# A change to a kernel

A Trainium2 kernel in raw Bass. Each change is traced through the code before it is run; then its result is given, and at the end why.

## The inputs

From the reference program:

~~~python
kernel_name = 'mk_cond_resid_d2_seqx_r8_a81c6f'
~~~

The reference program's inputs, by name, type and shape:

~~~text
x: float32 [128, 32, 128]
cond_8: float32 [128, 8]
L0_cond_skill_gate: float32 [8, 128, 512]
L0_cond_skill_up: float32 [8, 128, 512]
L0_cond_skill_down: float32 [8, 512, 128]
L0_cond_shared_gate: float32 [128, 512]
L0_cond_shared_up: float32 [128, 512]
L0_cond_shared_down: float32 [512, 128]
L1_cond_W_base: float32 [128, 128]
L1_cond_b_base: float32 [128]
L1_cond_As: float32 [8, 16, 128]
L1_cond_Bs: float32 [8, 128, 16]
~~~

## The kernel

This version passes the check below. Parts that the changes do not touch are left out, as marked.

~~~python
from contextlib import ExitStack
import numpy as np
import concourse.bass as bass
from concourse import mybir
P = 128
B, S, H, I = 128, 32, 128, 512
E, K = 8, 2
R, LORA_SCALE = 16, 2.0
NUM_MOE_LAYERS = 12
T = 16
N = T * S
TILES = B // T
HALF = E - 1
RT, RH, RN = 16, 8, 9
# ... lines 15 to 18 left out
END = NINE + RN
SLOTS = END + END % 2
W = RT * S
NB = I // P
FIRST = 3
SH = FIRST + UNITS
# ... lines 25 to 27 left out
GU = 2 * I
WC = GU + NB * H
NC = 3
WARM = 10
MARK = 5
# ... lines 33 to 56 left out
def moe_lora_kernel(nc, xT, cond, condT, skill_w, shared_w, lora_w, bias, const, outT):
    f32, f32r = mybir.dt.float32, mybir.dt.float32r
    i32, u32 = mybir.dt.int32, mybir.dt.uint32
    ALU, ACT, AX = mybir.AluOpType, mybir.ActivationFunctionType, mybir.AxisListType
    ENG = mybir.EngineType
    ds = bass.ds
    with ExitStack() as ctx:
        def sb(name, shape, dt=f32):
            return ctx.enter_context(nc.sbuf_tensor(name, shape, dt))
        def bank(name):
            return ctx.enter_context(nc.psum_tensor(name, [P, N], f32))
        def sem(name):
            return ctx.enter_context(nc.semaphore(name))
        acc = sb("acc", [P, B * S])
        x_hl = sb("x_hl", [P, 2, B * S], f32r)
# ... lines 72 to 75 left out
        sh_hi = sb("sh_hi", [P, WC], f32r)
        sh_lo = sb("sh_lo", [P, WC], f32r)
# ... lines 78 to 80 left out
        a_hi = [sb(f"a_hi{j}", [P, N], f32r) for j in range(NB)]
        a_lo = [sb(f"a_lo{j}", [P, N], f32r) for j in range(NB)]
# ... lines 83 to 92 left out
        pair, out_sb = ([w[:, i * N:(i + 1) * N] for i in range(3)] for w in w_raw)
        PAIRS, OUTS = len(pair), len(out_sb)
        const_sb = sb("const_sb", [P, C_END])
        logits = sb("logits", [P, E])
# ... lines 97 to 103 stand in the diff
        top_f = sb("top_f", [P, K])
        hot = sb("hot", [P, K, E])
        chosen = sb("chosen", [P, E])
        topsum = sb("topsum", [P, 2])
        wn = sb("wn", [P, 3, K])
        w_rep = sb("w_rep", [P, 2, K, P], f32r)
# ... lines 110 to 113 left out
        counts = sb("counts", [P, E])
        largest = sb("largest", [P, 1])
        big = sb("big", [P, E])
        first_rows = sb("first_rows", [P, E])
        put_nine = sb("put_nine", [P, E])
        odd = sb("odd", [P, E])
        before = sb("before", [P, 2, E, E])
# ... lines 121 to 133 left out
        w_slot = sb("w_slot", [P, SLOTS])
        expert_i = sb("expert_i", [1, 32], i32)
        slot_i = sb("slot_i", [1, SLOTS], i32)
        pos_i = sb("pos_i", [1, B, K], i32)
        G = [bank("G0"), bank("G1")]
        U = [bank("U0"), bank("U1")]
# ... lines 140 to 149 stand in the diff
        lora_in, bias_in, cond_er_in = sem("lora_in"), sem("bias_in"), sem("cond_er_in")
        raw_in = [sem("raw0_in"), sem("raw1_in")]
        negmax_ready, exp_done = sem("negmax_ready"), sem("exp_done")
        chosen_ready, counts_done = sem("chosen_ready"), sem("counts_done")
        weights_ready, w_rep_done, rep_ready = sem("weights_ready"), sem("w_rep_done"), sem("rep_ready")
        expert_ready, slots_ready = sem("expert_ready"), sem("slots_ready")
        tables_done, tables_ready = sem("tables_done"), sem("tables_ready")
        sh_hi_done, sh_lo_done = sem("sh_hi_done"), [sem(f"sh_lo{k}_done") for k in range(NC)]
        x_hi_done, x0_lo_done, x_lo_done = sem("x_hi_done"), sem("x0_lo_done"), sem("x_lo_done")
        lora_ready, lora_hi_done, lora_split = sem("lora_ready"), sem("lora_hi_done"), sem("lora_split")
        whi_done, gate_up_lo_done = sem("whi_done"), sem("gate_up_lo_done")
        full_down_lo_done, half_down_lo_done = sem("full_down_lo_done"), sem("half_down_lo_done")
        full_gathered, half_gathered = sem("full_gathered"), sem("half_gathered")
        gate_done, up_done, down_done = sem("gate_done"), sem("up_done"), sem("down_done")
        gelu_done, mul_done = sem("gelu_done"), sem("mul_done")
        ahi_done, alo_done = sem("ahi_done"), sem("alo_done")
        y_done = sem("y_done")
        pair_done, pairs_added = sem("pair_done"), sem("pairs_added")
        zhi_done, zlo_done = sem("zhi_done"), sem("zlo_done")
        h_done, hw_done = sem("h_done"), sem("hw_done")
        hhi_done, hlo_done = sem("hhi_done"), sem("hlo_done")
        o_done, out_ready = sem("o_done"), sem("out_ready")
        stored = [sem(f"stored{i}") for i in range(OUTS)]
        dve_step = sem("dve_step")
        warm_ready, pos_ready = sem("warm_ready"), sem("pos_ready")
# ... lines 175 to 204 left out
        def first_slot(v, kind):
            if kind == "h":
                return half(v - FIRST) * RH + FULL * RT
            if kind == "m":
                return (v - FIRST - 1) * RH
# ... lines 210 to 220 stand in the diff
            sp.dma_start(acc[:, 0:N], xT[:, 0:N]).then_inc(x0_in, 16)
            sp.dma_start(const_sb[:, 0:C_EARLY], const[:, 0:C_EARLY]).then_inc(const_in, 16)
            load_shared(1)
            load_shared(2)
            for t in range(1, TILES):
                sp.dma_start(acc[:, t * N:(t + 1) * N], xT[:, t * N:(t + 1) * N]).then_inc(x_in[t - 1], 16)
            sp.dma_start(const_sb[:, C_EARLY:], const[:, C_EARLY:]).then_inc(const_rest_in, 16)
            def fetch(v, par, before=None):
                e = sp.value_load(expert_i[0:1, ds(v - FIRST, 1)], min_val=0, max_val=E - 1)
                if before == "h":
                    sp.wait_ge(half_down_lo_done, number(v - 2, before))
                elif before is not None:
                    sp.wait_ge(full_down_lo_done, number(v - 2, before))
                sp.dma_start(w_raw[par][:], skill_w[ds(e, 1)].rearrange("e p c -> p (e c)")
                             ).then_inc(raw_in[par], 16)
            sp.wait_ge(expert_ready, 1)
            fetch(FIRST, 0)
            sp.wait_ge(sh_hi_done, NC)
            for k in range(NC):
                sp.wait_ge(sh_lo_done[k], 1)
# ... lines 241 to 254 left out
            for t in range(TILES - 1):
                sp.wait_ge(out_ready, t + 1)
                sp.dma_start(outT[:, t * N:(t + 1) * N], out_sb[t % OUTS]).then_inc(stored[t % OUTS], 16)
            t = TILES - 1
            for part in range(2):
                c = halves_of[part]
                sp.wait_ge(out_ready, t + 1 + part)
                sp.dma_start(outT[:, t * N:(t + 1) * N][:, c], out_sb[t % OUTS][:, c]).then_inc(stored[t % OUTS], 16)
            for i in range(OUTS):
                sp.wait_ge(stored[i], 16 * (len(range(i, TILES, OUTS)) + (i == t % OUTS)))
        @block.tensor
        def _(pe):
            def product(out, lhs, rhs, start, stop):
                pe.matmul(out, lhs[0], rhs[0], start=start, stop=False)
                pe.matmul(out, lhs[0], rhs[1], start=False, stop=False)
                return pe.matmul(out, lhs[1], rhs[0], start=False, stop=stop)
            def down(v, par, kind, ring, j, w):
                if j == 0:
                    if not (isinstance(v, int) and v < 2):
# ... lines 274 to 283 stand in the diff
                    b = blocks * j + i
                    c = slice(GU + b * H, GU + (b + 1) * H)
                    a = (ring + j) % NB
                    last = product(D[par][:, 0:n], (w[0][:, c], w[1][:, c]),
                                   (a_hi[a][:, i * n:(i + 1) * n], a_lo[a][:, i * n:(i + 1) * n]),
# ... lines 289 to 303 stand in the diff
                if this != "s":
                    r = v - FIRST
                    x = xg_half if this == "h" else xg[buf]
                    rhs = (x[:, 0, 0:n], x[:, 1, 0:n])
                    pe.wait_ge(half_gathered if this == "h" else full_gathered, number(v, this))
                else:
# ... lines 310 to 343 stand in the diff
                        if k == j:
                            f(*args)
            lora = [(lora_hi[:, k * P:(k + 1) * P], lora_lo[:, k * P:(k + 1) * P]) for k in range(3)]
            def lora_in_products(t):
# ... lines 348 to 351 left out
                product(HB[:], lora[0], z, True, True).then_inc(h_done, 1)
# ... lines 353 to 355 left out
            def lora_out_product(t):
                pe.wait_ge(hlo_done, t + 1)
                product(OB[:], lora[2], (h_hi[:], h_lo[:]), False, True).then_inc(o_done, 1)
            pe.wait_ge(warm_ready, 1)
            for _ in range(WARM):
                pe.matmul(OB[:, 0:P], g[3][:, 0:P], g[3][:, 0:P], start=True, stop=True)
            def count_products():
                pe.wait_ge(const_in, 16)
                pe.wait_ge(chosen_ready, 1)
                pe.matmul(HB[:, 0:E], const_sb[:, C_TRI:C_ONE], chosen[:], start=True, stop=True)
                pe.matmul(HB[:, E:2 * E], const_sb[:, C_ONE:C_STEP], chosen[:], start=True, stop=True
                          ).then_inc(counts_done, 1)
            def table_products():
                pe.wait_ge(slots_ready, 1)
                pe.wait_ge(rep_ready, 1)
                for k in range(K):
                    for part in range(2):
                        pe.matmul(OB[:, 0:SLOTS], w_rep[:, part, k, :], at_slot[:, k, :],
                                  start=k + part == 0, stop=k + part == K)
                for k in range(K):
                    pe.matmul(HB[:, 0:SLOTS], b_rep[:], at_slot[:, k, :], start=k == 0, stop=k == K - 1)
                for k in range(K):
# ... lines 378 to 390 stand in the diff
                unit(v + 1, 0, "h", "m", 2)
                unit(v + 2, 1, "m", "h", 0, buf=1)
                unit(v + 3, 0, "h", "m", 0)
            unit(LATE - 1, 1, "m", "h", 2, buf=0)
# ... lines 395 to 410 left out
            for part, p in enumerate(halves_of):
                pe.wait_ge(alo_done, first_step(SH + 4, "s") + NB + part)
                last = product(D[1][:, p], (sh_hi[:, c], sh_lo[:, c]), (a_hi[1][:, p], a_lo[1][:, p]),
                               False, part == 1)
            last.then_inc(down_done, 1)
            lora_out_product(6)
            z_last = acc[:, cols(7)]
            for part, p in enumerate(halves_of):
                pe.wait_ge(y_done, ALL + part)
                pe.matmul(G[part][:, p], lora_raw[:, 0:P], z_last[:, p], start=True, stop=True).then_inc(h_done, 1)
            for part, p in enumerate(halves_of):
                pe.matmul(U[part][:, p], lora_raw[:, P:2 * P], z_last[:, p], start=True, stop=False)
                pe.wait_ge(hw_done, 8 + part)
                pe.matmul(U[part][:, p], lora_raw[:, 2 * P:3 * P], h_last[:, p], start=False, stop=True
                          ).then_inc(o_done, 1)
# ... lines 426 to 445 stand in the diff
                c = slice(k * CH, (k + 1) * CH)
                act.activation(w_hi[par][:, c], w_raw[par][:, c], ACT.Copy).then_inc(whi_done, 1)
# ... lines 448 to 455 stand in the diff
                    first = isinstance(v, int) and q < 2
                    act.wait_ge(gate_done, q + 1)
                    if not (isinstance(v, int) and q < NB):
                        act.wait_ge(alo_done, q - NB + 1)
                    w = width(this)
                    act.activation(g[(ring + j) % NB][:, 0:w], G[j % 2][:, 0:w], ACT.Gelu_apprx_tanh
                                   ).then_inc(gelu_done, 1)
                    if not (early or j == caught_up):
                        high_part(q - 1, (ring + j - 1) % NB, w if j else width(before))
                    for k, on, chunk in splits(this) if nxt else ():
                        if k == j:
                            split_weights(v + on, (par + on) % 2, chunk)
                    for k, f, args in between:
                        if k == j:
# ... lines 470 to 475 stand in the diff
                    act.wait_ge(y_done, t + UNITS + 1)
                if t > 1:
                    act.wait_ge(h_done, t - 1)
                    act.wait_ge(o_done, t - 1)
                act.activation(z_hi[t % 2][:], acc[:, cols(t)], ACT.Copy).then_inc(zhi_done, 1)
            def split_h(t):
# ... lines 482 to 484 left out
                act.activation(h_hi[:], HB[:], ACT.Copy).then_inc(hhi_done, 1)
# ... lines 486 to 490 left out
                               ).then_inc(out_ready, 1)
            def tables():
                act.wait_ge(tables_done, 1)
                act.activation(slot_i[:], HB[0:1, 0:SLOTS], ACT.Copy, scale=float(S))
# ... lines 495 to 503 stand in the diff
                unit(v + 1, 0, "h", ring=2, nxt=True)
                unit(v + 2, 1, "m", ring=0, nxt=True)
                unit(v + 3, 0, "h", ring=0, nxt=True)
            unit(LATE - 1, 1, "m", nxt=True)
# ... lines 508 to 511 left out
            def split_lora():
                act.wait_ge(lora_ready, 1)
                act.activation(lora_hi[:], lora_raw[:], ACT.Copy).then_inc(lora_hi_done, 1)
# ... lines 515 to 521 left out
            last = first_step(SH + 4, "s")
# ... lines 523 to 539 left out
            for part, p in enumerate(halves_of):
                act.wait_ge(mul_done, last + NB + part)
                act.activation(a_hi[1][:, p], g[1][:, p], ACT.Copy).then_inc(ahi_done, 1)
            output(6, OB)
            act.wait_ge(stored[7 % OUTS], 16 * (7 // OUTS))
            for part, p in enumerate(halves_of):
                act.wait_ge(o_done, 8 + part)
# ... lines 547 to 549 left out
        def _(dve):
            count = [0]
            def step(instruction):
                count[0] += 1
                instruction.then_inc(dve_step, 1)
                return count[0]
            def seen(n):
                dve.wait_ge(dve_step, n)
            dve.memset(g[3][:], 1.0).then_inc(warm_ready, 1)
# ... lines 559 to 574 stand in the diff
                dve.tensor_tensor(sh_lo[:, c], w_raw[1][:, c], sh_hi[:, c].bitcast(f32), ALU.subtract
                                  ).then_inc(sh_lo_done[k], 1)
            def split_x(t, done):
                dve.wait_ge(x_hi_done, t + 1)
# ... lines 579 to 630 stand in the diff
            def number_fulls():
                seen(count[0])
                seen(step(dve.tensor_tensor(
                    before[:, 1], tri, fulls[:].unsqueeze(1).to_broadcast([P, E, E]), ALU.mult)))
# ... lines 635 to 637 left out
            def compare_units():
# ... lines 639 to 649 left out
            def name_experts():
                seen(count[0])
                seen(step(dve.tensor_tensor(
                    past[:, 0:UNITS - 1, E - 1:], own[:, 0:UNITS - 1],
                    owner[0:1, :].unsqueeze(1).to_broadcast((1, UNITS - 1, E)), ALU.mult)))
# ... lines 655 to 660 stand in the diff
                seen(step(dve.tensor_tensor(moved[:], in_half[:], apart, ALU.mult)))
                seen(step(dve.tensor_tensor(place, at_full, moved[:], ALU.add)))
                seen(step(dve.tensor_tensor(place, place, put_nine[:], ALU.add)))
# ... lines 664 to 670 stand in the diff
            def split_weights(v, par, k):
                dve.wait_ge(whi_done, NC * (v - FIRST) + k + 1)
                c = slice(k * CH, (k + 1) * CH)
                dve.tensor_tensor(w_lo[par][:, c], w_raw[par][:, c], w_hi[par][:, c].bitcast(f32),
                                  ALU.subtract).then_inc(full_down_lo_done if k == 2 else gate_up_lo_done, 1)
# ... lines 676 to 682 stand in the diff
                early = isinstance(v, int) and v < FIRST
                for j in range(steps_of(this)):
                    q = first_step(v, this) + j
                    a = (ring + j) % NB
# ... lines 687 to 693 stand in the diff
                    for k, f, args in between:
                        if k == j:
                            f(*args)
                    if early:
                        low_part(q, a)
            def finish_routed(v, par, kind):
                m, slot = rows(kind), first_slot(v, kind)
                dve.wait_ge(down_done, v + 1)
                dve.tensor_tensor(y[:, ds(slot * S, m * S)].rearrange("p (b s) -> p b s", s=S),
                                  D[par][:, 0:m * S].rearrange("p (b s) -> p b s", s=S),
                                  w_slot[:, ds(slot, m)].unsqueeze(2).to_broadcast([P, m, S]),
                                  ALU.mult).then_inc(y_done, 1)
            def finish_shared(v, par, t, added=0):
# ... lines 707 to 709 left out
                dve.tensor_tensor(acc[:, cols(t)], D[par][:], acc[:, cols(t)], ALU.add).then_inc(y_done, 1)
            def add_pairs(t, finished=0):
# ... lines 712 to 714 left out
                dve.tensor_tensor(acc[:, cols(t)], acc[:, cols(t)], pair[t % PAIRS], ALU.add).then_inc(pairs_added, 1)
# ... lines 716 to 719 left out
            def weigh_h(t, h_bank, out):
                dve.wait_ge(h_done, t + 1)
                dve.tensor_tensor(out.rearrange("p (b s) -> p b s", s=S),
                                  h_bank[:].rearrange("p (b s) -> p b s", s=S),
                                  cond_er[:, ds(t * T, T)].unsqueeze(2).to_broadcast([P, T, S]),
                                  ALU.mult).then_inc(hw_done, 1)
            def split_h(t):
                dve.wait_ge(hhi_done, t + 1)
                dve.tensor_tensor(h_lo[:], HB[:], h_hi[:].bitcast(f32), ALU.subtract).then_inc(hlo_done, 1)
            def split_steps(v, par, this, nxt):
                return [(k, split_weights, (v + on, (par + on) % 2, chunk))
                        for k, on, chunk in splits(this) if not (nxt == "h" and on == 1 and chunk == 2)]
            def mixed(v, ring, nxt="h"):
                unit(v, 1, "m", ring, split_steps(v, 1, "m", nxt) + [(3, finish_routed, (v - 1, 0, "h"))])
            def half_unit(v, ring):
# ... lines 735 to 743 stand in the diff
            unit(2, 1, ring=0, between=split_steps(2, 1, "s", "h") + [(1, slot_weights_copied, ()),
                                                                      (2, finish_shared, (1, 0, 1))])
            unit(FIRST, 0, "h", 0, split_steps(FIRST, 0, "h", "m") + [(1, finish_shared, (2, 1, 2))], caught_up=0)
            seen(weighed[0])
            with dve.Fori(FIRST + 1, LATE - 4, 4) as v:
                mixed(v, 2)
                half_unit(v + 1, 2)
                mixed(v + 2, 0)
                half_unit(v + 3, 0)
            mixed(LATE - 1, 2, "f")
# ... lines 754 to 762 left out
            def scale_cond():
                dve.wait_ge(cond_er_in, 16 * R)
                dve.tensor_scalar(cond_er[:], cond_er[:], LORA_SCALE, None, ALU.mult).then_inc(dve_step, 1)
# ... lines 766 to 784 left out
            last = first_step(SH + 4, "s")
# ... lines 786 to 808 left out
            for part, p in enumerate(halves_of):
                dve.wait_ge(ahi_done, last + NB + part)
                dve.tensor_tensor(a_lo[1][:, p], g[1][:, p], a_hi[1][:, p].bitcast(f32), ALU.subtract
                                  ).then_inc(alo_done, 1)
# ... lines 813 to 815 left out
            for p in halves_of:
                dve.tensor_tensor(z_last[:, p], D[1][:, p], z_last[:, p], ALU.add).then_inc(y_done, 1)
            for part, p in enumerate(halves_of):
                rows_of = cond_er[:, ds(7 * T + part * T // 2, T // 2)].unsqueeze(2).to_broadcast([P, T // 2, S])
                dve.wait_ge(h_done, 8 + part)
# ... lines 821 to 824 left out
        def _(pool):
            pool.wait_ge(const_in, 16)
            pool.tensor_copy(b_rep[:], const_sb[:, C_B:C_B + 1].to_broadcast([P, P]))
            def split_shared(k):
                c = slice(k * CH, (k + 1) * CH)
                pool.wait_ge(sh_hi_done, k + 1)
                pool.tensor_tensor(sh_lo[:, c], w_raw[1][:, c], sh_hi[:, c].bitcast(f32), ALU.subtract
# ... lines 832 to 842 stand in the diff
                pool.tensor_tensor(x_hl[:, 1, c], acc[:, c], x_hl[:, 0, c].bitcast(f32), ALU.subtract
                                   ).then_inc(x_lo_done, 1)
            def mark_slots():
                pool.wait_ge(const_rest_in, 16)
                pool.tensor_copy(ident[:], const_sb[:, C_ID:C_END])
                pool.wait_ge(pos_ready, 1)
# ... lines 849 to 855 stand in the diff
                split_x(t)
            pool.wait_ge(tables_ready, 1)
            pool.wait_ge(x0_lo_done, 1)
            pool.wait_ge(x_lo_done, TILES - 1)
            def gather(v, kind, buf=None, after=None, its="m"):
                if after is not None:
                    its = "h" if kind == "h" else its
                    pool.wait_ge(up_done, first_step(after, its) + steps_of(its))
# ... lines 864 to 868 left out
                for i in range(rows(kind)):
                    last = pool.tensor_copy(x[:, :, i * S:(i + 1) * S], x_hl[:, :, ds(row[i], S)])
                last.then_inc(half_gathered if kind == "h" else full_gathered, 1)
            def split_down(v):
                c = slice(2 * CH, 3 * CH)
                pool.wait_ge(whi_done, NC * (v - FIRST) + NC)
# ... lines 875 to 899 left out
            def add_rows(t):
                flat = pos_i[:].rearrange("p b k -> p (b k)")
                for h in range(2):
# ... lines 903 to 910 left out
                    for i in range(T // 2):
                        c = (h * T // 2 + i) * S
                        last = pool.tensor_tensor(pair[t % PAIRS][:, c:c + S], y[:, ds(at[2 * i], S)],
# ... lines 914 to 918 left out
def kernel(**inputs):
# ... lines 920 to 922 left out
    cond = np.asarray(inputs["cond_8"])
    def packed(gate, up, down):
# ... lines 925 to 927 left out
        both = np.concatenate([gate, up], axis=-2).reshape(*lead, H, GU)
        down = np.moveaxis(down.reshape(*lead, NB, P, H), -3, -2).reshape(*lead, P, NB * H)
# ... lines 930 to 951 left out
~~~

## The check

Each version is built for the chip and then run in the instruction-level simulator with its race detector on. The run must end, and the outputs must be finite and agree with the reference within bounds. A version can fail by a data race, a semaphore race, a deadlock, NaN or inf, wrong values, a read of memory that it has not written, or a refusal by the build. The simulator fills memory that was never written with NaN and refuses most reads of bytes that still belong to an earlier tile.

## Change 1, to the kernel above

~~~diff
--- before.py
+++ after.py
@@ -97,7 +97,7 @@
         negmax = sb("negmax", [P, 2])
         expd = sb("expd", [P, E])
         expsum = sb("expsum", [P, 2])
-        gelu_unused = sb("gelu_unused", [P, 1])
+        unused = sb("unused", [P, 2])
         probs = sb("probs", [P, E])
         top = sb("top", [P, 8])
         top_i = sb("top_i", [P, 8], u32)
@@ -140,10 +140,11 @@
         D = [bank("D0"), bank("D1")]
         HB, OB = bank("HB"), bank("OB")
         POS = N - 3 * E * E
-        small = [D[0][:, k * E:(k + 1) * E] for k in range(E)]
+        small = [HB[:, (k + 2) * E:(k + 3) * E] for k in range(E)]
         ceil_count, odd_before, past_rest, start_again, at_full, apart, place, owner = small
-        tri = D[0][:, E * E:2 * E * E].rearrange("p (e f) -> p e f", f=E)
-        numbers, by_size, rank, length, to_nine = (D[0][:, (2 * E + k) * E:(2 * E + k + 1) * E] for k in range(5))
+        tri = HB[:, (2 + E) * E:(2 + 2 * E) * E].rearrange("p (e f) -> p e f", f=E)
+        numbers, by_size, rank, length, to_nine = (
+            HB[:, (2 + 2 * E + k) * E:(3 + 2 * E + k) * E] for k in range(5))
         cond_in, const_in, const_rest_in = sem("cond_in"), sem("const_in"), sem("const_rest_in")
         x0_in, shared_in = sem("x0_in"), [sem(f"shared{k}_in") for k in range(NC)]
         x_in = [sem(f"x{t}_in") for t in range(1, TILES)]
@@ -210,11 +211,12 @@
             if kind == "n":
                 return NINE
             return (v - LATE + HALF) * RT
+        def early_u(q):
+            return (U[0], U[1], OB)[q % 3] if q < NB + 2 else U[q % 2]
         def half(r):
             return r // 2 if isinstance(r, int) else r >> 1
         @block.sync
         def _(sp):
-            sp.dma_start(logits[:], cond).then_inc(cond_in, 16)
             def load_shared(k):
                 c = slice(k * CH, (k + 1) * CH)
                 sp.dma_start(w_raw[1][:, c], shared_w[:, c]).then_inc(shared_in[k], 16)
@@ -274,10 +276,6 @@
                         pe.wait_ge(y_done, v - 1)
                     if kind != "s":
                         pe.wait_ge(half_down_lo_done if kind == "h" else full_down_lo_done, number(v, kind))
-                    elif isinstance(v, int) and v == 0:
-                        pe.wait_ge(sh_lo_done[2], 1)
-                    elif isinstance(v, int) and v == 1:
-                        pe.wait_ge(slots_ready, 1)
                 pe.wait_ge(alo_done, first_step(v, kind) + j + 1)
                 blocks, n = NB // steps_of(kind), rows(kind) * S
                 for i in range(blocks):
@@ -289,15 +287,47 @@
                                    start=b == 0, stop=b == NB - 1)
                 if b == NB - 1:
                     last.then_inc(down_done, 1)
-            def first_product(w, rhs):
+            def first_unit(count_products):
+                x_hi, x_lo = x_hl[:, 0, 0:N], x_hl[:, 1, 0:N]
+                def part(bank, w, c, x, start=False, stop=False):
+                    return pe.matmul(bank[:], w[:, c:c + P], x, start=start, stop=stop)
+                pe.wait_ge(sh_hi_done, 1)
                 pe.wait_ge(x_hi_done, 1)
-                pe.wait_ge(sh_hi_done, 1)
-                pe.matmul(G[0][:], w[0][:, 0:P], rhs[0], start=True, stop=False)
+                part(G[0], sh_hi, 0, x_hi, start=True)
+                part(U[0], sh_hi, P, x_hi, start=True)
+                pe.wait_ge(sh_lo_done[0], 1)
+                part(G[0], sh_lo, 0, x_hi)
+                part(U[0], sh_lo, P, x_hi)
                 pe.wait_ge(x0_lo_done, 1)
-                pe.matmul(G[0][:], w[0][:, 0:P], rhs[1], start=False, stop=False)
-                pe.wait_ge(sh_lo_done[0], 1)
-                pe.matmul(G[0][:], w[1][:, 0:P], rhs[0], start=False, stop=True).then_inc(gate_done, 1)
-            def unit(v, par, this, before, ring, t=None, buf=None, after_step=(), after_gate=None):
+                part(G[0], sh_hi, 0, x_lo, stop=True).then_inc(gate_done, 1)
+                part(U[0], sh_hi, P, x_lo, stop=True).then_inc(up_done, 1)
+                product(G[1][:], (sh_hi[:, 2 * P:3 * P], sh_lo[:, 2 * P:3 * P]), (x_hi, x_lo), True, True
+                        ).then_inc(gate_done, 1)
+                product(U[1][:], (sh_hi[:, 3 * P:4 * P], sh_lo[:, 3 * P:4 * P]), (x_hi, x_lo), True, True
+                        ).then_inc(up_done, 1)
+                count_products()
+                pe.wait_ge(sh_hi_done, 2)
+                pe.wait_ge(gelu_done, 1)
+                part(G[0], sh_hi, 4 * P, x_hi, start=True)
+                part(G[0], sh_hi, 4 * P, x_lo)
+                part(OB, sh_hi, 5 * P, x_hi, start=True)
+                part(OB, sh_hi, 5 * P, x_lo)
+                pe.wait_ge(sh_lo_done[1], 1)
+                part(G[0], sh_lo, 4 * P, x_hi, stop=True).then_inc(gate_done, 1)
+                part(OB, sh_lo, 5 * P, x_hi, stop=True).then_inc(up_done, 1)
+                pe.wait_ge(sh_hi_done, 3)
+                pe.wait_ge(alo_done, 1)
+                part(D[1], sh_hi, GU, a_hi[0][:], start=True)
+                part(D[1], sh_hi, GU, a_lo[0][:])
+                pe.wait_ge(gelu_done, 2)
+                product(G[1][:], (sh_hi[:, 6 * P:7 * P], sh_lo[:, 6 * P:7 * P]), (x_hi, x_lo), True, True
+                        ).then_inc(gate_done, 1)
+                product(U[0][:], (sh_hi[:, 7 * P:8 * P], sh_lo[:, 7 * P:8 * P]), (x_hi, x_lo), True, True
+                        ).then_inc(up_done, 1)
+                pe.wait_ge(sh_lo_done[2], 1)
+                part(D[1], sh_lo, GU, a_hi[0][:])
+                down(0, 1, "s", 0, 1, (sh_hi, sh_lo))
+            def unit(v, par, this, before, ring, t=None, buf=None, after_step=()):
                 w = (sh_hi, sh_lo) if this == "s" else (w_hi[par], w_lo[par])
                 w_before = (sh_hi, sh_lo) if before == "s" else (w_hi[1 - par], w_lo[1 - par])
                 blocks, n = NB // steps_of(this), rows(this) * S
@@ -310,34 +340,28 @@
                     rhs = tuple(x_hl[:, k, ds(t * N, N)] for k in range(2))
                 for j in range(steps_of(this)):
                     q = first_step(v, this) + j
-                    first = isinstance(v, int) and q < 2
                     if blocks * j % 2 == 0 and this != "s":
                         pe.wait_ge(gate_up_lo_done, 2 * r + 1 + blocks * j // 2)
-                    if j == 2 and isinstance(v, int) and v == 0:
-                        pe.wait_ge(sh_lo_done[1], 1)
-                    if not first:
-                        pe.wait_ge(gelu_done, q - 1)
-                    if isinstance(v, int) and q == 0:
-                        first_product(w, rhs)
-                    for i in range(blocks if not (isinstance(v, int) and q == 0) else 0):
+                    pe.wait_ge(gelu_done, q - 1)
+                    for i in range(blocks):
                         c = 2 * (blocks * j + i) * P
                         last = product(G[j % 2][:, i * n:(i + 1) * n], (w[0][:, c:c + P], w[1][:, c:c + P]),
                                        rhs, True, True)
-                    if not (isinstance(v, int) and q == 0):
-                        last.then_inc(gate_done, 1)
-                    if after_gate is not None and j == 0:
-                        after_gate()
-                    if not first:
-                        early = isinstance(v, int) and q < NB * FIRST + 2
-                        pe.wait_ge(alo_done if early else mul_done, q - 1)
+                    last.then_inc(gate_done, 1)
+                    early = isinstance(v, int) and v < FIRST
+                    u_bank = early_u(q) if early else U[j % 2]
+                    if isinstance(v, int) and q < NB * FIRST + 2:
+                        pe.wait_ge(alo_done, q - 2 if q < 2 * NB else q - 1)
+                    else:
+                        pe.wait_ge(mul_done, q - 1)
                     for i in range(blocks):
                         c = 2 * (blocks * j + i) * P + P
-                        last = product(U[j % 2][:, i * n:(i + 1) * n], (w[0][:, c:c + P], w[1][:, c:c + P]),
+                        last = product(u_bank[:, i * n:(i + 1) * n], (w[0][:, c:c + P], w[1][:, c:c + P]),
                                        rhs, True, True)
                     last.then_inc(up_done, 1)
                     if j >= 2:
                         down(v, par, this, ring, j - 2, w)
-                    elif before is not None:
+                    else:
                         k = steps_of(before)
                         down(v - 1, 1 - par, before, (ring - k) % NB, k - 2 + j, w_before)
                     for k, f, args in after_step:
@@ -378,13 +402,13 @@
                     last = pe.matmul((HB, OB)[k][:, POS:POS + B], pos_rep[:, k, :], ident[:],
                                      start=True, stop=True)
                 last.then_inc(tables_done, 1)
-            unit(0, 1, "s", None, 0, t=0, after_gate=count_products)
+            first_unit(count_products)
             pe.wait_ge(x_hi_done, 2)
             pe.wait_ge(x_lo_done, 1)
-            unit(1, 0, "s", "s", 0, t=1, after_step=[(2, table_products, ())])
+            unit(1, 0, "s", "s", 0, t=1)
             pe.wait_ge(x_hi_done, 3)
             pe.wait_ge(x_lo_done, 2)
-            unit(2, 1, "s", "s", 0, t=2)
+            unit(2, 1, "s", "s", 0, t=2, after_step=[(0, table_products, ())])
             unit(FIRST, 0, "h", "s", 0)
             with pe.Fori(FIRST + 1, LATE - 4, 4) as v:
                 unit(v, 1, "m", "h", 2, buf=0)
@@ -426,20 +450,24 @@
         @block.scalar
         def _(act):
             act.dma_start(w_raw[1][:, 0:CH], shared_w[:, 0:CH]).then_inc(shared_in[0], 16)
-            act.wait_ge(negmax_ready, 1)
-            act.activation(expd[:], logits[:], ACT.Exp, bias=negmax[:, 1:2], scale=1.0,
-                           accum_out=expsum[:, 0:1]).then_inc(exp_done, 1)
+            act.dma_start(logits[:], cond).then_inc(cond_in, 16)
+            act.wait_ge(warm_ready, 1)
+            act.activation(unused[:, 0:1], g[3][:, 0:1], ACT.Exp)
             def split_x(t):
                 act.wait_ge(x0_in if t == 0 else x_in[t - 1], 16)
                 act.activation(x_hl[:, 0, t * N:(t + 1) * N], acc[:, t * N:(t + 1) * N], ACT.Copy
                                ).then_inc(x_hi_done, 1)
-            split_x(0)
-            for k in range(NC):
+            def split_shared(k):
                 act.wait_ge(shared_in[k], 16)
                 c = slice(k * CH, (k + 1) * CH)
                 act.activation(sh_hi[:, c], w_raw[1][:, c], ACT.Copy).then_inc(sh_hi_done, 1)
-                if k == 0:
-                    act.activation(gelu_unused[:], negmax[:, 1:2], ACT.Gelu_apprx_tanh)
+            split_shared(0)
+            act.wait_ge(negmax_ready, 1)
+            act.activation(expd[:], logits[:], ACT.Exp, bias=negmax[:, 1:2], scale=1.0,
+                           accum_out=expsum[:, 0:1]).then_inc(exp_done, 1)
+            split_x(0)
+            act.activation(unused[:, 1:2], g[3][:, 0:1], ACT.Gelu_apprx_tanh)
+            split_shared(1)
             def split_weights(v, par, k):
                 if k == 0:
                     act.wait_ge(raw_in[par], 16 * half(v - FIRST) + 16)
@@ -448,8 +476,9 @@
             def high_part(q, a, w=N):
                 early = isinstance(q, int) and q < NB * FIRST
                 act.wait_ge(mul_done, q + 1)
-                act.activation(a_hi[a][:, 0:w], U[q % 2][:] if early else g[a][:, 0:w], ACT.Copy).then_inc(ahi_done, 1)
-            def unit(v, par, this="s", ring=2, nxt=False, between=(), caught_up=None, before="f"):
+                act.activation(a_hi[a][:, 0:w], early_u(q)[:] if early else g[a][:, 0:w], ACT.Copy).then_inc(ahi_done, 1)
+            def unit(v, par, this="s", ring=2, nxt=False, between=(), caught_up=None, before="f",
+                     after_step=()):
                 early = isinstance(v, int) and v < FIRST
                 for j in range(steps_of(this)):
                     q = first_step(v, this) + j
@@ -470,6 +499,9 @@
                             f(*args)
                     if early:
                         high_part(q, (ring + j) % NB)
+                    for k, f, args in after_step:
+                        if k == j:
+                            f(*args)
             def split_z(t):
                 act.wait_ge(pairs_added, t + 1)
                 if t >= FIRST:
@@ -495,9 +527,23 @@
                 act.activation(pos_i[:, :, 0], HB[0:1, POS:POS + B], ACT.Copy, scale=float(S))
                 act.activation(pos_i[:, :, 1], OB[0:1, POS:POS + B], ACT.Copy, scale=float(S)
                                ).then_inc(tables_ready, 1)
-            unit(0, 1, ring=0, between=[((t - 1) // 2, split_x, (t,)) for t in range(1, TILES)])
-            unit(1, 0, ring=0, between=[(3, tables, ())])
-            unit(2, 1, ring=0, nxt=True)
+            def first_gelu(q):
+                act.wait_ge(gate_done, q + 1)
+                act.activation(g[q][:], G[q % 2][:], ACT.Gelu_apprx_tanh).then_inc(gelu_done, 1)
+            first_gelu(0)
+            first_gelu(1)
+            high_part(0, 0)
+            split_shared(2)
+            first_gelu(2)
+            split_x(1)
+            high_part(1, 1)
+            first_gelu(3)
+            high_part(2, 2)
+            split_x(2)
+            high_part(3, 3)
+            split_x(3)
+            unit(1, 0, ring=0, after_step=[(j, split_x, (4 + j,)) for j in range(NB)])
+            unit(2, 1, ring=0, nxt=True, between=[(1, tables, ())])
             unit(FIRST, 0, "h", ring=0, nxt=True, caught_up=0)
             with act.Fori(FIRST + 1, LATE - 4, 4) as v:
                 unit(v, 1, "m", ring=2, nxt=True)
@@ -559,16 +605,6 @@
             dve.wait_ge(cond_in, 16)
             seen(step(dve.reduce_max(negmax[:, 0:1], logits[:], AX.X)))
             dve.tensor_scalar(negmax[:, 1:2], negmax[:, 0:1], -1.0, None, ALU.mult).then_inc(negmax_ready, 1)
-            dve.wait_ge(exp_done, 1)
-            seen(step(dve.reciprocal(expsum[:, 1:2], expsum[:, 0:1])))
-            seen(step(dve.tensor_scalar(probs[:], expd[:], expsum[:, 1:2], None, ALU.mult)))
-            seen(step(dve.max(top[:], probs[:])))
-            found = step(dve.max_index(top_i[:], top[:], probs[:]))
-            summed = step(dve.tensor_tensor(topsum[:, 0:1], top[:, 0:1], top[:, 1:2], ALU.add))
-            seen(found)
-            index = step(dve.tensor_copy(top_f[:], top_i[:, 0:K]))
-            seen(summed)
-            inverted = step(dve.reciprocal(topsum[:, 1:2], topsum[:, 0:1]))
             def split_shared(k):
                 dve.wait_ge(sh_hi_done, k + 1)
                 c = slice(k * CH, (k + 1) * CH)
@@ -579,52 +615,60 @@
                 c = slice(t * N, (t + 1) * N)
                 dve.tensor_tensor(x_hl[:, 1, c], acc[:, c], x_hl[:, 0, c].bitcast(f32), ALU.subtract
                                   ).then_inc(done, 1)
+            split_shared(0)
+            dve.wait_ge(exp_done, 1)
+            seen(step(dve.reciprocal(expsum[:, 1:2], expsum[:, 0:1])))
+            seen(step(dve.tensor_scalar(probs[:], expd[:], expsum[:, 1:2], None, ALU.mult)))
             split_x(0, x0_lo_done)
-            split_shared(0)
+            seen(step(dve.max(top[:], probs[:])))
+            found = step(dve.max_index(top_i[:], top[:], probs[:]))
+            summed = step(dve.tensor_tensor(topsum[:, 0:1], top[:, 0:1], top[:, 1:2], ALU.add))
+            seen(found)
+            index = step(dve.tensor_copy(top_f[:], top_i[:, 0:K]))
+            seen(summed)
+            inverted = step(dve.reciprocal(topsum[:, 1:2], topsum[:, 0:1]))
             dve.wait_ge(const_in, 16)
             seen(index)
-            marked = step(dve.tensor_tensor(
+            seen(step(dve.tensor_tensor(
                 hot[:], const_sb[:, C_IOTA:C_IOTA + E].unsqueeze(1).to_broadcast([P, K, E]),
-                top_f[:].unsqueeze(2).to_broadcast([P, K, E]), ALU.is_equal))
-            seen(inverted)
-            normal = step(dve.tensor_scalar(wn[:, 0, :], top[:, 0:K], topsum[:, 1:2], None, ALU.mult))
-            seen(marked)
+                top_f[:].unsqueeze(2).to_broadcast([P, K, E]), ALU.is_equal)))
             dve.tensor_tensor(chosen[:], hot[:, 0, :], hot[:, 1, :], ALU.add).then_inc(chosen_ready, 1)
-            seen(normal)
-            scale = 1.0 / NUM_MOE_LAYERS
-            partly = step(dve.tensor_scalar(wn[:, 1, :], wn[:, 0, :], 1.0 - scale, None, ALU.mult))
-            seen(partly)
-            dve.scalar_tensor_tensor(wn[:, 2, :], wn[:, 0, :], scale, wn[:, 1, :], ALU.mult, ALU.add
-                                     ).then_inc(weights_ready, 1)
+            def normal_weights():
+                seen(inverted)
+                seen(step(dve.tensor_scalar(wn[:, 0, :], top[:, 0:K], topsum[:, 1:2], None, ALU.mult)))
+                scale = 1.0 / NUM_MOE_LAYERS
+                seen(step(dve.tensor_scalar(wn[:, 1, :], wn[:, 0, :], 1.0 - scale, None, ALU.mult)))
+                dve.scalar_tensor_tensor(wn[:, 2, :], wn[:, 0, :], scale, wn[:, 1, :], ALU.mult, ALU.add
+                                         ).then_inc(weights_ready, 1)
             rank_in, length_in = HB[:, 0:E], HB[:, E:2 * E]
             tables = (1, UNITS, E)
-            def count_units():
+            def shorten_largest():
+                dve.wait_ge(counts_done, 1)
                 step(dve.tensor_copy(tri, const_sb[:, C_TRI8:C_B].rearrange("p (e f) -> p e f", f=E)))
                 step(dve.tensor_copy(numbers, const_sb[:, C_IOTA:C_IOTA + E]))
-                dve.wait_ge(counts_done, 1)
                 seen(step(dve.scalar_tensor_tensor(
                     by_size, length_in, float(E), const_sb[:, C_IOTA:C_IOTA + E], ALU.mult, ALU.subtract)))
                 seen(step(dve.reduce_max(largest[:], by_size, AX.X)))
                 seen(step(dve.tensor_scalar(big[:], by_size, largest[:, 0:1], None, ALU.is_equal)))
-                shorter = step(dve.scalar_tensor_tensor(length, big[:], -float(RN), length_in, ALU.mult, ALU.add))
+                step(dve.scalar_tensor_tensor(length, big[:], -float(RN), length_in, ALU.mult, ALU.add))
                 step(dve.scalar_tensor_tensor(rank, big[:], -float(RN), rank_in, ALU.mult, ALU.add))
-                seen(shorter)
+            def count_units():
+                seen(count[0])
+                step(dve.tensor_scalar(first_rows[:], rank, 0.0, None, ALU.is_lt))
                 seen(step(dve.tensor_tensor(
                     more[:], length.unsqueeze(2).to_broadcast([P, E, 2 * STEPS]),
                     const_sb[:, C_STEP:C_TRI8].unsqueeze(1).to_broadcast([P, E, 2 * STEPS]), ALU.is_gt)))
                 step(dve.reduce_sum(ceil_count, more[:, :, 0:STEPS], AX.X))
                 seen(step(dve.reduce_sum(counts[:], more[:, :, STEPS:], AX.X)))
-                left = step(dve.tensor_tensor(odd[:], ceil_count, counts[:], ALU.subtract))
+                step(dve.tensor_tensor(odd[:], ceil_count, counts[:], ALU.subtract))
                 step(dve.scalar_tensor_tensor(rest[:], counts[:], -float(RT), rank, ALU.mult, ALU.add))
                 step(dve.scalar_tensor_tensor(past_rest, counts[:], -float(RT), rank, ALU.mult, ALU.add))
-                seen(left)
-                seen(step(dve.tensor_tensor(before[:, 0], tri, odd[:].unsqueeze(1).to_broadcast([P, E, E]), ALU.mult)))
-                step(dve.reduce_sum(odd_before, before[:, 0], AX.X))
             def keep_halves():
                 seen(count[0])
+                seen(step(dve.tensor_tensor(before[:, 0], tri, odd[:].unsqueeze(1).to_broadcast([P, E, E]), ALU.mult)))
+                seen(step(dve.reduce_sum(odd_before, before[:, 0], AX.X)))
                 halved = step(dve.scalar_tensor_tensor(halves[:], odd_before, float(HALF), odd[:], ALU.is_lt, ALU.mult))
                 step(dve.scalar_tensor_tensor(at_half[:], odd_before, -float(RH), rest[:], ALU.mult, ALU.add))
-                step(dve.tensor_scalar(first_rows[:], rank, 0.0, None, ALU.is_lt))
                 seen(halved)
                 step(dve.tensor_tensor(fulls[:], ceil_count, halves[:], ALU.subtract))
                 step(dve.scalar_tensor_tensor(in_half[:], past_rest, 0.0, halves[:], ALU.is_ge, ALU.mult))
@@ -655,6 +699,7 @@
                 seen(step(dve.reduce_sum(expert_f[:], past[:], AX.X)))
                 dve.tensor_copy(expert_i[:, 0:UNITS], expert_f[:]).then_inc(expert_ready, 1)
             def place_rows():
+                seen(count[0])
                 seen(step(dve.scalar_tensor_tensor(at_full, start[:], float(RT), rank, ALU.mult, ALU.add)))
                 seen(step(dve.scalar_tensor_tensor(
                     apart, at_half[:], float(NINE - RH), at_full, ALU.add, ALU.subtract)))
@@ -664,7 +709,6 @@
                 seen(step(dve.tensor_tensor(
                     place_k[:], hot[:], place.unsqueeze(1).to_broadcast([P, K, E]), ALU.mult)))
                 dve.reduce_sum(pos[:], place_k[:], AX.X).then_inc(pos_ready, 1)
-            count_units()
             def slot_weights():
                 dve.wait_ge(tables_done, 1)
                 return step(dve.tensor_copy(w_slot[:], OB[:, 0:SLOTS]))
@@ -676,7 +720,7 @@
             def low_part(q, a, w=N):
                 early = isinstance(q, int) and q < NB * FIRST
                 dve.wait_ge(ahi_done, q + 1)
-                dve.tensor_tensor(a_lo[a][:, 0:w], U[q % 2][:] if early else g[a][:, 0:w],
+                dve.tensor_tensor(a_lo[a][:, 0:w], early_u(q)[:] if early else g[a][:, 0:w],
                                   a_hi[a][:, 0:w].bitcast(f32), ALU.subtract
                                   ).then_inc(alo_done, 1)
             def unit(v, par, this="s", ring=2, between=(), caught_up=None, before="f"):
@@ -687,7 +731,8 @@
                     dve.wait_ge(gelu_done, q + 1)
                     dve.wait_ge(up_done, q + 1)
                     w = width(this)
-                    dve.tensor_tensor(U[j % 2][:] if early else g[a][:, 0:w], g[a][:, 0:w], U[j % 2][:, 0:w], ALU.mult
+                    u_bank = early_u(q) if early else U[j % 2]
+                    dve.tensor_tensor(u_bank[:] if early else g[a][:, 0:w], g[a][:, 0:w], u_bank[:, 0:w], ALU.mult
                                       ).then_inc(mul_done, 1)
                     if not (early or j == caught_up):
                         low_part(q - 1, (ring + j - 1) % NB, w if j else width(before))
@@ -735,9 +780,10 @@
                 unit(v, 0, "h", ring, split_steps(v, 0, "h", "m") + [(1, finish_routed, (v - 1, 1, "m"))])
             def full(v, par, before="f"):
                 unit(v, par, "f", 2, split_steps(v, par, "f", "f") + [(3, finish_routed, (v - 1, 1 - par, before))])
-            unit(0, 1, ring=0, between=[(0, keep_halves, ()), (0, number_fulls, ()), (1, compare_units, ()),
-                                         (2, name_experts, ()), (3, place_rows, ())])
-            unit(1, 0, ring=0, between=[(2, finish_shared, (0, 1, 0))])
+            unit(0, 1, ring=0, between=[(0, normal_weights, ()), (1, shorten_largest, ()), (2, count_units, ()),
+                                        (3, keep_halves, ())])
+            unit(1, 0, ring=0, between=[(0, number_fulls, ()), (1, compare_units, ()), (2, name_experts, ()),
+                                        (2, finish_shared, (0, 1, 0)), (3, place_rows, ())])
             weighed = [0]
             def slot_weights_copied():
                 weighed[0] = slot_weights()
@@ -832,11 +878,12 @@
                                    ).then_inc(sh_lo_done[k], 1)
             split_shared(1)
             split_shared(2)
-            pool.wait_ge(weights_ready, 1)
-            w_all = wn[:, 2, :].unsqueeze(2).to_broadcast([P, K, P])
-            pool.tensor_copy(w_rep[:, 0], w_all).then_inc(w_rep_done, 1)
-            pool.wait_ge(w_rep_done, 1)
-            pool.tensor_tensor(w_rep[:, 1], w_all, w_rep[:, 0].bitcast(f32), ALU.subtract).then_inc(rep_ready, 1)
+            def repeat_weights():
+                pool.wait_ge(weights_ready, 1)
+                w_all = wn[:, 2, :].unsqueeze(2).to_broadcast([P, K, P])
+                pool.tensor_copy(w_rep[:, 0], w_all).then_inc(w_rep_done, 1)
+                pool.wait_ge(w_rep_done, 1)
+                pool.tensor_tensor(w_rep[:, 1], w_all, w_rep[:, 0].bitcast(f32), ALU.subtract).then_inc(rep_ready, 1)
             def split_x(t):
                 pool.wait_ge(x_hi_done, t + 1)
                 c = slice(t * N, (t + 1) * N)
@@ -849,7 +896,9 @@
                 for k in range(K):
                     pool.tensor_scalar(at_slot[:, k, :], const_sb[:, C_IOTA:C_ID], pos[:, k:k + 1], None, ALU.is_equal)
                 pool.tensor_copy(pos_rep[:], pos[:].unsqueeze(2).to_broadcast([P, K, P])).then_inc(slots_ready, 1)
-            for t in range(1, MARK):
+            split_x(1)
+            repeat_weights()
+            for t in range(2, MARK):
                 split_x(t)
             mark_slots()
             for t in range(MARK, TILES):
~~~

### Trace

1. The diff in order.
- `gelu_unused` becomes `unused` [P, 2].
- The DVE scratch (`small`, `tri`, `numbers`…) moves from D[0] to HB columns 16 to 183.
- `early_u(q)` is new: U0, U1, OB in rotation for q<6, then U[q%2].
- The `logits` load moves from SP to ACT.
- PE: two waits leave `down`; `first_unit` replaces unit 0; the U waits become `alo_done` q-2 below q=8; `table_products` moves to unit 2, step 0.
- ACT: Exp, `split_shared` and `split_x` are reordered; `first_gelu` is added; `tables` moves to unit 2, step 1.
- DVE: routing work is spread over units 0 and 1.
- Pool: `split_x(1)` precedes `repeat_weights`.

2. New names. `unused` columns 0 and 1 are only written. Their source `g[3]` is memset by DVE and guarded by `act.wait_ge(warm_ready, 1)`. `first_gelu(3)` overwrites `g[3]` only after `gate_done` 4. The PE warm-up matmuls precede that on a queue where MATMULs complete in program order, and the ACT readers precede `split_shared(2)`, whose `sh_hi_done` 3 PE waits for before it raises `gate_done` 4.

3. HB layout. `small` covers 16..79, `tri` 80..143 and the last five 144..183. The counts occupy 0..15, and POS is 512-192=320. Nothing overlaps the live counts. Does DVE write `tri` while PE writes HB? `shorten_largest` now starts with `dve.wait_ge(counts_done, 1)`, ahead of the `tri` and `numbers` copies, which closes it.

4. Does `table_products` overwrite HB scratch still in use? It waits `slots_ready`, which Pool raises after `pos_ready`. DVE raises that at the end of `place_rows`, whose earlier operations are each passed through `seen`. The DVE operations printed take at most one PSUM tensor each, as they did in D[0]: `at_half` and `moved` are SBUF, while `rank` and `at_full` are PSUM. The interiors of `compare_units` and part of `number_fulls` are left out.

5. The rotating U bank, by hand.
- q=2 OB: only warm-ups came before.
- q=3 U0: needs low part 0; `pe.wait_ge(alo_done, 1)` stands before it.
- q=4 U1: last user q=1, needs 2, waits 2.
- q=5 OB: needs 3, waits 3.
- q=6 U0: last user q=3, needs 4, waits 4.
- q=7 U1: last user q=4, needs 5, waits 5.
- q=8 U0: last user q=6, needs 7, waits 7.
- q=9: needs 8, waits 8.
- q=12 in U0: waits 11, and q=10 was its last user.

DVE's multiply and low part and ACT's high part all use `early_u(q)`. Table products on OB come after the wait for 7, hence after q=5's low part (6).

6. G and D. G[0] at q=2 waits `gelu_done` 1 and G[1] at q=3 waits 2; unit 1 waits q-1. D[1] opens with `part(D[1], sh_hi, GU, a_hi[0][:], start=True)`, adds two more products, and `down(0, 1, "s", 0, 1, …)` continues with start False. Unit 1 then issues k-2+j = 2 and 3, with stop at b=3. Other matmuls between them lie in other banks, so the zero region of D[1] stays intact. Unit 2 reuses D[1] after `y_done` 1, from `finish_shared(0, 1, 0)`.

7. The removed waits. `sh_lo_done[2]` is now waited in `first_unit`, and `sh_lo_done[1]` too. The `slots_ready` wait at v=1 protected D[0] scratch, which no longer lives there. `sh_hi_done` 2 and 3 are explicit.

8. Are `a_hi`/`a_lo` reused too soon? High part 4 writes `a_hi[0]` after `mul_done` 5, so after `up_done` 5. PE issues that after all three D[1] products on `a_*[0]`. At q=6, down j=2 was issued in unit 1 step 0, before `up_done` 7.

9. Deadlock at the start. ACT `split_shared(0)`, then `negmax_ready`, needs only DMA and DVE. DVE `split_shared(0)` needs `sh_hi_done` 1, then `exp_done`. PE then emits gate and up 1 and 2 from chunk 0 (CH=512, four blocks of P), then counts. ACT runs gelu 0, gelu 1 and high part 0. DVE step 0 supplies mul 1 without needing counts. `split_shared(2)` follows; gate 3 needs `sh_lo_done[1]`, which Pool does after `sh_hi_done` 2. DVE step 1 needs `counts_done`, already issued ahead of it. No cycle appears.

10. Deadlock later. `table_products` needs `pos_ready`, from DVE unit 1 step 3, which needs `up_done` 8 and `gelu_done` 8; PE has emitted its gate and up by then. Pool's `split_x(4)` needs `x_hi_done` 5, raised after unit 1 step 0. `repeat_weights` needs DVE unit 0 step 0. ACT `tables` at unit 2 step 1 needs only `tables_done`, and gate 10 follows that product on PE. `expert_ready` comes in unit 1, before ACT needs `raw_in[0]` in unit 2.

11. ACT `tables` reads `OB[0:1, POS:POS + B]` and DVE `slot_weights` reads `OB[:, 0:SLOTS]`. Are they ordered? Before, `tables` ran in unit 1 step 3, ahead of `gelu_done` 10, for which DVE waited. Now it follows that gelu, so both wait only for `tables_done`, and no printed edge orders them. The Trainium skill's PSUM page says simultaneous ScalarE and VectorE reads of one bank × quadrant collide on silicon, reads against reads included. Here the columns are disjoint and neither access writes, so no bytes can be changed by their order; a detector of conflicting writes sees nothing. Whether the check flags a read pair is not settled by the code.

12. Acc hazards. `finish_shared(1…)` follows `down_done` 2, hence PE's wait `x_lo_done` 1, hence Pool's read of tile 1. Tile 0 was split by DVE itself, and `finish_shared(0, 1, 0)` follows `down_done` 1, hence PE's wait `x0_lo_done` 1, hence that read.

13. Weighing. Banks, waits and start-up order close. The riskiest new access is OB as third U bank, closed by `pe.wait_ge(alo_done, q - 2 if q < 2 * NB else q - 1)`. The remaining exposure is the unordered read pair on OB, which would make it a bank conflict if reads are counted. The forecast is a pass, with that reservation.

Verdict before the run: it passes the check (chance of passing: 69 in 100).

### Result

The version failed with a data race.

~~~text
PsumBankConflict: PSUM bank conflict (core 0): DVE READ(OB) and the earlier Activation READ(OB) both use PSUM bank 7, partitions 0-31, and nothing orders them: the earlier instruction is Activation instruction #40 and engine DVE is only synchronized with Activation instructions through #37.
Prior Instruction I-1526 : ACT Activation out=[dt.int32@pos_i_set+1:[[256, 1], [2, 128]]] in=[dt.float32@OB_set+320:[[512, 1], [1, 128]], 0, 32, 0] func=ActivationFunctionType.Copy  update:S[tables_ready]++1
Current Instruction I-2209 : DVE TensorCopy wait:S[tables_done]>=1 out=[dt.float32@w_slot_set:[[306, 128], [1, 306]]] in=[dt.float32@OB_set:[[512, 128], [1, 306]]]  update:S[dve_step]++1
~~~

## Trying a fix

Step 11 found it: Activation #40 reads OB into `pos_i`, DVE's I-2209 reads OB into `w_slot`, both behind `tables_done`, and DVE is synchronized only through #37. Waiting for `tables_ready`, which the last Activation read raises, supplies the missing order and keeps the moved tables.

~~~diff
--- before.py
+++ after.py
@@ -711,5 +711,5 @@
                 dve.reduce_sum(pos[:], place_k[:], AX.X).then_inc(pos_ready, 1)
             def slot_weights():
-                dve.wait_ge(tables_done, 1)
+                dve.wait_ge(tables_ready, 1)
                 return step(dve.tensor_copy(w_slot[:], OB[:, 0:SLOTS]))
             def split_weights(v, par, k):
~~~

`tables_ready` follows the Activation read of OB, so the DVE copy comes after it. The PE writes remain ordered before both. No cycle should arise: ACT runs `tables` before high part 9, needing no later DVE step, and DVE's low part 9 already waited for that high part. The risk left is a second conflict, in HB or a left-out line, that the first message hid; the traced banks make this the smaller likelihood. Chance of passing: 86 in 100.

The patched version passed the check.

The run confirms that waiting for `tables_ready` orders the `w_slot` copy after the OB read and that no second fault stops the check; the patched version was not run on a chip. This cures the fault. It gives up the chance that DVE's copy overlaps the activations in `tables`, HB reads included. The change's placement of `tables` in unit 2 stays, and no other printed place needs mending.

## Why change 1 failed

The deciding rule is the PSUM skill page's: two engines on one bank and 32-partition quadrant must be ordered, two reads included. Before the change `tables` ran in unit 1, step 3; `high_part(7)` followed it on ACT, and DVE's low part waited for `ahi_done` 8 before `slot_weights`. On a chip (not run) overlapping reads raise `PSUM_COLLISION` and mostly return wrong data.

The trace in hindsight. Step 11 found the exact pair and its missing order, then went wrong: "neither access writes, so no bytes can be changed by their order; a detector of conflicting writes sees nothing." It assumed that a race needs a write and that disjoint columns help. The skill page it had just cited says that colliding reads get wrong data, and that disjoint columns of the bank collide too. The check's printed text names data races without saying whether a PSUM bank conflict counts as one, so "Whether the check flags a read pair is not settled" was fair.

Step 13 then ranked this as a reservation and called the third U bank the riskiest access, where a known unordered pair should have decided the forecast. Its "Banks, waits and start-up order close" does not hold for OB in the failing version, where no wait orders the two readers; in the patched version `tables_ready` does. The deciding counts of steps 3 and 5 (HB columns up to 183, the `alo_done` waits for q=3 to 12) hold.

To carry over. When a PSUM read is moved to another point of an engine's program, check that a semaphore still orders it against every other engine's access to that bank and quadrant, reads and disjoint columns included. A shared wait on the producer does not order two readers.
